# A change to a kernel

A Trainium2 kernel in raw Bass. Each change is traced through the code before it is run; then its result is given, and at the end why.

## The kernel

This version passes the check below. Parts that the changes do not touch are left out, as marked.

~~~python
import math
from contextlib import ExitStack
import concourse.bass as bass
from concourse import mybir
F32 = mybir.dt.float32
F16 = mybir.dt.float16
BF16 = mybir.dt.bfloat16
I32 = mybir.dt.int32
ALU = mybir.AluOpType
ACT = mybir.ActivationFunctionType
AX_X = mybir.AxisListType.X
SUM = bass.bass_isa.ReduceOp.add
P = 128
# ... lines 14 to 23 left out
EXP, TOPK, HID = 8, 4, 1024
HC = HID // P
SLOTS = 256
SB = SLOTS // P
BLOCKS = (TOPK * B * N + EXP * (P - 1)) // P
FULL = (BLOCKS - EXP) // SB
ETILES = FULL + BLOCKS - SB * FULL
# ... lines 31 to 34 left out
INIT_SLOTS = P
CAP = B * N
REC = 16
RING = 8
ROWS = B * N + TRASH
FLAT = XH * KEYS
FCH = -(-FLAT // P)
ROW = 2 * C
LN_EPS = 1e-5
MASKED = -1e30
XSCALE = 64.0
WTARGET = 2.0 ** 14
ROOT_BIAS = 2.0 ** 64
PER = N * B // P
HTARGET = 2.0 ** 10
LOGIT0 = 1024 - 512 - XPC * KEYS
CONST_STEPS = 25 + 3 * FCH + TOPK + EXP
IDENT_MADE, ONES_MADE = 2, 3
PIECES = 4
ROUTE_STEPS = 16
HALVES = 2
HT = TB // HALVES
KG = 4
EXPONENT = 0x7F800000
SPAN = [(c * P // KEYS, -(-min((c + 1) * P, FLAT) // KEYS)) for c in range(FCH)]
SPAN_MAX = max(b - a for a, b in SPAN)
# ... lines 61 to 67 stand in the diff
    b, i = divmod(s, TB + 1)
    return TB * b + i if 0 <= b < B and i < TB else None
def chain_tile(s, d):
    return first_tile(s - (TB + 1) - d)
# ... lines 72 to 80 stand in the diff
        return [(b, t // HT, t % HT)]
    if b == B - 1 and t < HT // 2:
        return [(b, 0, 2 * t), (b, 0, 2 * t + 1)]
    return []
def bank_uses():
    tr, sm, big = {}, {}, {}
    def use(table, *key):
        table[key] = len(table)
    for w in range(4):
        for o in range(CC):
            use(tr, "w", w, o)
    use(tr, "x", 0)
    for half in range(CC):
        use(sm, "cv", half)
    for s in range(STEPS):
        a, after = first_tile(s), first_tile(s + 1)
        c0, c1, c2, c3, c4 = (chain_tile(s, d) for d in range(5))
        b, i = divmod(s - TB - 2, TB + 1)
        if i == 0 and 0 <= b < B:
            for c in range(CC):
                use(sm, "kt", b, c)
        if c1 is not None:
            use(tr, "z", c1)
        if c0 is not None:
            use(tr, "q", c0)
        if a is not None:
# ... lines 107 to 113 left out
        if split_piece(s) is not None:
            use(sm, "nm", split_piece(s))
# ... lines 116 to 130 left out
            use(sm, "rt", c4)
        if closing(s) is not None:
            for c in range(CC):
                use(sm, "st", closing(s), c)
        for half in range(HALVES):
            b, i = divmod(s - HALF_STEPS[half], TB + 1)
            if i == 1 and 0 <= b < B:
                use(sm, "pos", b, half)
    use(sm, "cnt")
    return tr, sm, big
TR, SM, BIG = bank_uses()
BIG_ORDER = list(BIG)
def layer_kernel(nc, x, ctx, mask, Wq, bq, Wk, bk, Wv, bv, Wo, bo, ln_g, ln_b, xb, router, up, down, out):
    rows = nc.dram_tensor("token_rows", [ROWS, ROW // 2], F32, kind="Internal").ap()
    acc = nc.dram_tensor("token_sums", [ROWS, C], F32, kind="Internal").ap()
    slots = nc.dram_tensor("slot_records", [EXP * CAP, REC], I32, kind="Internal").ap()
    with ExitStack() as all_:
        def keep(name, shape, dt):
            return all_.enter_context(nc.sbuf_tensor(name, shape, dt))
        k = {
            "wu": keep("w_up", [P, EXP, 2, CC, HID], F16),
            "wd": keep("w_down", [P, EXP, 2, HC, C], F16),
            "wpow": keep("w_pow", [P, 2 * EXP], F32),
            "counted": keep("counted", [P, EXP, HT + 1], F32),
            "ident": keep("ident", [P, P], F32),
            "ones": keep("ones", [P, P], F32),
# ... lines 157 to 163 stand in the diff
def attention(nc, k, rows, acc, slots, x, ctx, mask, Wq, bq, Wk, bk, Wv, bv, Wo, bo, ln_g, ln_b, xb, router, up, down):
    st = ExitStack()
    with st:
        def sb(name, shape, dt=F32):
            return st.enter_context(nc.sbuf_tensor(name, shape, dt))
        def ps(name, shape, dt=F32):
            return st.enter_context(nc.psum_tensor(name, shape, dt))
        def sem(name):
            return st.enter_context(nc.semaphore(name))
        ident, ones, nhalf, counted = k["ident"], k["ones"], k["nhalf"], k["counted"]
        QK = sb("QK", [P, TB, 2 * C])
        V = sb("V", [P, TB, CC, P + 1])
        XA = sb("XA", [P, 2, C])
        XRES = sb("XRES", [P, 2, C])
        Z = sb("Z", [P, C])
        X1 = sb("X1", [P, 3, C])
        X2 = sb("X2", [P, 3, C])
        XR = sb("XR", [P, 2, ROW], F16)
        wqkv = sb("wqkv", [P, CC, 3 * C])
        woT = sb("woT", [P, CC, C])
        bias = sb("bias", [P, 3 * C])
        cvec = sb("cvec", [P, C])
        xT = sb("xinT", [P, CC, P])
        qT = sb("qT", [P, CC, P])
        zT = sb("zT", [P, CC, P])
        x1T = sb("x1T", [P, CC, P])
# ... lines 190 to 228 left out
        before = sb("before", [P, P])
# ... lines 230 to 240 left out
        wcl = sb("wcl", [P, 1])
        wrp = sb("wrp", [P, 1])
        wsc = sb("wsc", [P, 1])
        trans = [ps(f"trans{i}", [P, 4, P]) for i in range(2)]
        small = [ps(f"small{i}", [P, 512]) for i in range(2)]
        big = [ps(f"big{i}", [P, 1024]) for i in range(2)]
        w_nat = QK[:, :, :].rearrange("p t c -> p (t c)")[:, 0:4 * CC * C].rearrange("p (w o c) -> p w o c", w=4, o=CC)
        slots_init = k["wu"][:, 0].rearrange("p s c h -> p (s c h)").bitcast(I32).rearrange("p (s w) -> p s w", w=REC)
        zeros = k["wu"][:, 1].rearrange("p s c h -> p (s c h)").bitcast(F32)[:, 0:C]
        spare = QK[:, :, :].rearrange("p t c -> p (t c)")
        carved = [0]
        def carve(*shape):
            n = math.prod(shape)
            at = spare[:, carved[0]:carved[0] + n]
            carved[0] += n
            return at.rearrange("p (a b) -> p a b", b=shape[1]) if len(shape) == 2 else at
        steps, cmpt, tiles, endt, start, first = carve(PER), carve(EXP, PER), carve(EXP), carve(EXP), carve(EXP), carve(EXP)
        blocks, endb, startb = carve(EXP), carve(EXP), carve(EXP)
        expert_slot, iof, io, expi = carve(EXP), carve(ETILES), carve(ETILES).bitcast(I32), carve(EXP).bitcast(I32)
        past, hot, parts = carve(ETILES, EXP + 1), carve(ETILES, EXP), carve(ETILES, EXP)
        inv, fac, slot_sum, te = carve(2 * EXP), carve(3, EXP), carve(ETILES), carve(ETILES)
        made, table_step = sem("made"), sem("table_step")
        setup_loaded, setup_loaded2 = sem("setup_loaded"), sem("setup_loaded2")
        consts, zeros_ready, zeros_stored = sem("consts"), sem("zeros_ready"), sem("zeros_stored")
        slots_made, slots_cleared = sem("slots_made"), sem("slots_cleared")
        xa_loaded = [sem(f"xa_loaded{i}") for i in range(2)]
        xres_loaded = [sem(f"xres_loaded{i}") for i in range(2)]
        acc_stored = [sem(f"acc_stored{i}") for i in range(3)]
        rows_stored = [sem(f"rows_stored{i}") for i in range(2)]
        scattered = [sem(f"scattered{h}") for h in range(HALVES)]
        ctx_loaded, mask_loaded, w_loaded, vx_loaded = sem("ctx_loaded"), sem("mask_loaded"), sem("w_loaded"), sem("vx_loaded")
        tr_ready, tr_copied = sem("tr_ready"), sem("tr_copied")
        sm_ready, sm_free = sem("sm_ready"), sem("sm_free")
        big_ready, big_free = sem("big_ready"), sem("big_free")
        lnbb_ready, woT_ready = sem("lnbb_ready"), sem("woT_ready")
        mask_step, mask_ready = sem("mask_step"), sem("mask_ready")
        kv_ready, qm_ready, qs_ready, qe_ready, kmx_ready = (
            sem("kv_ready"), sem("qm_ready"), sem("qs_ready"), sem("qe_ready"), sem("kmx_ready"))
        kdown_ready, state_ready = sem("kdown_ready"), sem("state_ready")
        kdiag_ready, ks_ready, ke_ready, rst_ready = sem("kdiag_ready"), sem("ks_ready"), sem("ke_ready"), sem("rst_ready")
        rden_ready, xc_ready = sem("rden_ready"), sem("xc_ready")
        stat_ready = [sem(f"stat_ready{i}") for i in range(3)]
        mv_ready = [sem(f"mv_ready{i}") for i in range(3)]
        ve_ready = [sem(f"ve_ready{i}") for i in range(3)]
        rstd_ready = [sem(f"rstd_ready{i}") for i in range(3)]
        z_ready, x1_ready, x2_ready = sem("z_ready"), sem("x1_ready"), sem("x2_ready")
        xm_ready, xmb_ready, p_ready, xr8_ready, r2_ready = (
            sem("xm_ready"), sem("xmb_ready"), sem("p_ready"), sem("xr8_ready"), sem("r2_ready"))
        hi_ready, lo_ready = sem("hi_ready"), sem("lo_ready")
        route_step, le_shift, le_ready, counted_ready = sem("route_step"), sem("le_shift"), sem("le_ready"), sem("counted_ready")
        records_step, records_ready = sem("records_step"), sem("records_ready")
        wsq_ready, wstep, wsc_ready, whi_ready, w_split = (
            sem("wsq_ready"), sem("wstep"), sem("wsc_ready"), sem("whi_ready"), sem("w_split"))
        x_in = x.rearrange("b (t p) c -> (b t) p c", p=P)
        rows_out = rows[0:B * N, :].rearrange("(t p) r -> t p r", p=P)
        acc_out = acc[0:B * N, :].rearrange("(t p) c -> t p c", p=P)
        up_in = up.rearrange("e (c p) h -> e p c h", p=P)
        down_in = down.rearrange("e (c p) d -> e p c d", p=P)
        def tr_bank(key):
            return trans[TR[key] % 2]
        def sm_bank(key):
            return small[SM[key] % 2]
        def big_bank(key):
# ... lines 304 to 310 stand in the diff
        def _(sp):
            for w, mat in enumerate((Wq, Wk, Wv, Wo)):
                sp.dma_start(w_nat[:, w, :, :], mat.rearrange("(o p) c -> p o c", p=P)).then_inc(setup_loaded, 16)
                if w < 2:
                    sp.dma_start(XA[:, w, :], x_in[w]).then_inc(xa_loaded[w], 16)
            for w, vec in enumerate((bq, bk, bv)):
                sp.dma_start(bias[:, w * C:(w + 1) * C], vec.partition_broadcast(P)).then_inc(setup_loaded2, 16)
            sp.dma_start(cvec[:, :], bo.partition_broadcast(P)).then_inc(setup_loaded2, 16)
            sp.dma_start(bcol[:, :], xb.partition_broadcast(P)).then_inc(setup_loaded2, 16)
            sp.dma_start(gb[:, 0, :], ln_g.rearrange("(c p) -> p c", p=P), allow_slow_non_contiguous=True).then_inc(setup_loaded2, 16)
            sp.dma_start(gb[:, 1, :], ln_b.rearrange("(c p) -> p c", p=P), allow_slow_non_contiguous=True).then_inc(setup_loaded2, 16)
            sp.dma_start(rw[:, :, :], router.rearrange("(c p) e -> p c e", p=P)).then_inc(setup_loaded2, 16)
            def load_input(g):
                sp.wait_ge(tr_ready, TR["x", g - 2] + 1)
                sp.dma_start(XA[:, g % 2, :], x_in[g]).then_inc(xa_loaded[g % 2], 16)
            def load_residual(g):
                if g >= 2:
                    sp.wait_ge(sm_free, SM["wo", g - 2] + 1)
                sp.dma_start(XRES[:, g % 2, :], x_in[g]).then_inc(xres_loaded[g % 2], 16)
            def load_context(b):
                if b >= 1:
                    sp.wait_ge(sm_ready, SM["kt", b - 1, CC - 1] + 1)
                    sp.wait_ge(mask_ready, b)
                sp.dma_start(ctx_sb[:, :], ctx[b, :, 0:C]).then_inc(ctx_loaded, 16)
                sp.dma_start(mint[:, :], mask[b:b + 1, :]).then_inc(mask_loaded, 16)
            def load_values(b):
                if b == 0:
                    sp.wait_ge(consts, CONST_STEPS)
                else:
                    sp.wait_ge(sm_ready, SM["pv", TB * b - 1] + 1)
                for c, p, h, key, n in SEGMENTS:
                    sp.dma_start(vx[p:p + n, c, h - SPAN[c][0], 0:XD], ctx[b, key:key + n, C + h * XD:C + (h + 1) * XD]).then_inc(vx_loaded, 16)
            def clear_memory():
                sp.wait_ge(zeros_ready, 1)
                for j in range(SB):
                    at = slice(B * N + j * P, B * N + (j + 1) * P)
                    sp.dma_start(rows[at, :], zeros).then_inc(zeros_stored, 16)
                    sp.dma_start(acc[at, :], zeros).then_inc(zeros_stored, 16)
                sp.wait_ge(slots_made, 2)
                for i in range(EXP * CAP // (P * INIT_SLOTS)):
                    sp.dma_start(slots[i * P * INIT_SLOTS:(i + 1) * P * INIT_SLOTS, :].rearrange("(p s) w -> p s w", p=P), slots_init
                                 ).then_inc(slots_cleared, 16)
            def load_piece(n):
# ... lines 354 to 361 stand in the diff
                sp.wait_ge(x2_ready, g + 1)
                sp.dma_start(acc_out[g], X2[:, g % 3, :]).then_inc(acc_stored[g % 3], 16)
                sp.wait_ge(hi_ready, g + 1)
                sp.wait_ge(lo_ready, g + 1)
                sp.dma_start(rows_out[g], XR[:, g % 2, :].bitcast(F32)).then_inc(rows_stored[g % 2], 16)
            for s in range(STEPS):
                g = first_tile(s + 2)
                if g is not None and g >= 2:
                    load_input(g)
                g = chain_tile(s + 1, 1)
                if g is not None:
                    load_residual(g)
                b, i = divmod(s - TB, TB + 1)
                if i == 0 and 0 <= b < B:
# ... lines 376 to 385 stand in the diff
            for i in range(3):
                sp.wait_ge(acc_stored[i], 16 * len(range(i, NT, 3)))
            for i in range(2):
                sp.wait_ge(rows_stored[i], 16 * len(range(i, NT, 2)))
        @block.gpsimd
        def _(pool):
            n = [0]
            def done(ins):
                n[0] += 1
                ins.then_inc(consts, 1)
                pool.wait_ge(consts, n[0])
            done(pool.memset(ident[:, :], 0.0))
            done(pool.affine_select(out=ident[:, :], in_=ident[:, :], compare_op=ALU.not_equal, fill=1.0,
                                    base=0, pattern=[[-1, P]], channel_multiplier=1))
            done(pool.memset(ones[:, :], 1.0))
            done(pool.memset(V[:, :, :, P:P + 1], 1.0))
            pool.memset(zeros, 0.0).then_inc(zeros_ready, 1)
            done(pool.memset(slots_init[:, :, :], 0))
            pool.iota(slots_init[:, :, 0:1].rearrange("p s w -> p (s w)"), pattern=[[1, INIT_SLOTS]], base=0, channel_multiplier=INIT_SLOTS).then_inc(slots_made, 1)
            done(pool.memset(nhalf[:, :], -0.5))
            done(pool.memset(one16[:, :], 1.0))
            done(pool.memset(vx[:, :, :, :], 0.0))
            for c, (h0, h1) in enumerate(SPAN):
                col = vx[:, c, 0:h1 - h0, XD]
                done(pool.memset(col, 1.0))
                done(pool.affine_select(out=col, in_=col, compare_op=ALU.is_ge, fill=0.0, base=c * P - h0 * KEYS,
# ... lines 412 to 453 left out
            def mask_row(b):
                pool.wait_ge(mask_loaded, 16 * (b + 1))
# ... lines 456 to 467 left out
            for s in range(STEPS):
# ... lines 469 to 486 left out
                b, i = divmod(s - TB - 1, TB + 1)
                if i == 0 and 0 <= b < B:
                    mask_row(b)
                if s == STEPS - 2:
                    pool.wait_ge(tr_ready, TR["q", NT - 1] + 1)
                    pool.iota(io[:, :], pattern=[[1, ETILES]], base=0, channel_multiplier=0).then_inc(made, 1)
                    pool.iota(expi[:, :], pattern=[[CAP, EXP]], base=0, channel_multiplier=0).then_inc(made, 1)
                    pool.memset(past[:, :, 0:1], 1.0).then_inc(made, 1)
                    pool.wait_ge(made, 1)
                    pool.tensor_copy(iof[:, :], io[:, :]).then_inc(made, 1)
                    pool.wait_ge(made, 2)
                    pool.tensor_copy(expert_slot[:, :], expi[:, :]).then_inc(made, 1)
            for t in range(HT):
                scatter(B - 1, HALVES - 1, t * TOPK, TOPK)
            for half in range(HALVES):
                pool.wait_ge(scattered[half], 16 * HT * TOPK * B)
        @block.scalar
        def _(act):
            for w in range(4):
                for o in range(CC):
                    act.wait_ge(tr_ready, TR["w", w, o] + 1)
                    dst = wqkv[:, :, w * C + o * P:w * C + (o + 1) * P] if w < 3 else woT[:, :, o * P:(o + 1) * P]
                    act.activation(dst, tr_bank(("w", w, o))[:, 0:CC, :], ACT.Copy).then_inc(tr_copied, 1)
            def copy_turned(dst, kind, g, scale=1.0):
                act.wait_ge(tr_ready, TR[kind, g] + 1)
                act.activation(dst[:, :, :], tr_bank((kind, g))[:, 0:CC, :], ACT.Copy, scale=scale).then_inc(tr_copied, 1)
            def copy_probs(kind, g):
                rows_, at, n = (P, 0, 4) if kind == "pa" else (FLAT - 4 * P, 4, 1)
                act.wait_ge(tr_ready, TR[kind, g] + 1)
                if g >= 1:
                    act.wait_ge(sm_ready, SM["pv", g - 1] + 1)
                act.activation(pT[0:rows_, at:at + n, :], tr_bank((kind, g))[0:rows_, 0:n, :], ACT.Copy).then_inc(tr_copied, 1)
            def high_place(n):
                wt = (k["wu"], k["wd"])[n % 2]
                return wt[:, n // 2, 0, :, :].rearrange("p c h -> p (c h)")
            def square_sum(n):
                act.wait_ge(w_loaded, 16 * (n + 1))
                act.activation(high_place(n).bitcast(BF16), staging(n), ACT.Square, accum_out=wsq[:, 0:1]).then_inc(wsq_ready, 1)
            def split_high(n):
                act.wait_ge(wsc_ready, n + 1)
                act.activation(high_place(n), staging(n), ACT.Copy, scale=wsc[:, 0:1]).then_inc(whi_ready, 1)
            def shares(b, half):
                act.wait_ge(le_shift, HALVES * b + half + 1)
                at = slice(HT * half, HT * (half + 1))
                act.activation(le[:, at, :], le[:, at, :], ACT.Exp).then_inc(le_ready, 1)
            copy_turned(xT, "x", 0)
            for s in range(STEPS):
                a, after = first_tile(s), first_tile(s + 1)
                c0, c1, c2, c3, c4 = (chain_tile(s, d) for d in range(5))
                if c1 is not None:
                    copy_turned(zT, "z", c1)
                if c0 is not None:
                    copy_turned(qT, "q", c0)
                if a is not None:
                    act.wait_ge(big_ready, BIG["qkv", a] + 1)
                    if a >= TB:
                        act.wait_ge(sm_ready, SM["st", a // TB - 1, CC - 1] + 1)
                    src = big_bank(("qkv", a))
                    act.activation(QK[:, a % TB, C:2 * C], src[:, 0:C], ACT.Copy).then_inc(kv_ready, 1)
                    act.activation(V[:, a % TB, :, 0:P], src[:, C:2 * C].rearrange("p (c d) -> p c d", c=CC), ACT.Copy).then_inc(kv_ready, 1)
                if c2 is not None:
                    copy_turned(x1T, "x1", c2, XD ** -0.5)
                if after is not None:
                    copy_turned(xT, "x", after)
                for half in range(HALVES):
                    b, i = divmod(s - HALF_STEPS[half] - 1, TB + 1)
                    if i == 0 and 0 <= b < B:
                        shares(b, half)
# ... lines 555 to 563 stand in the diff
                b = closing(s)
                if b is not None:
                    for q in range(KG):
                        act.wait_ge(ks_ready, KG * b + q + 1)
                        at = slice(q * TB // KG, (q + 1) * TB // KG)
                        act.activation(QK[:, at, C:2 * C], QK[:, at, C:2 * C], ACT.Exp).then_inc(ke_ready, 1)
                if c4 is not None:
                    act.wait_ge(x2_ready, c4 + 1)
                    if c4 >= 2:
                        act.wait_ge(rows_stored[c4 % 2], 16 * (c4 // 2))
                    act.activation(XR[:, c4 % 2, 0:C], X2[:, c4 % 3, :], ACT.Copy, scale=XSCALE).then_inc(hi_ready, 1)
                    copy_turned(x2T, "x2", c4)
# ... lines 576 to 583 stand in the diff
                dve.wait_ge(sm_ready, SM[key] + 1)
                return sm_bank(key)
            dve.wait_ge(setup_loaded2, 16 * 8)
            dve.wait_ge(consts, ONES_MADE)
            for c in range(CC):
                dve.tensor_scalar(kdiag[:, c, :], ones[:, :], gb[:, 1, c:c + 1], None, ALU.mult).then_inc(lnbb_ready, 1)
            for c in range(CC):
                cv = small_wait(("cv", c))
                dve.tensor_tensor(cvec[:, c * P:(c + 1) * P], cv[:, 0:P], cvec[:, c * P:(c + 1) * P], ALU.add).then_inc(sm_free, 1)
            for c in range(CC):
                dve.tensor_scalar(woT[:, c, :], woT[:, c, :], gb[:, 0, c:c + 1], None, ALU.mult).then_inc(woT_ready, 1)
            def scale(n):
                at = k["wpow"][:, n:n + 1]
                norm2 = small_wait(("nm", n))
                dve.tensor_scalar(wcl[:, :], norm2[:, 0:1], 1e-30, None, ALU.max).then_inc(sm_free, 1)
                dve.wait_ge(sm_free, SM["nm", n] + 1)
                dve.tensor_scalar(wcl[:, :].bitcast(I32), wcl[:, :].bitcast(I32), 1, EXPONENT, ALU.logical_shift_right, ALU.bitwise_and).then_inc(wstep, 1)
                dve.wait_ge(wstep, 3 * n + 1)
                dve.tensor_scalar(at, wcl[:, :], ROOT_BIAS, None, ALU.mult).then_inc(wstep, 1)
                dve.wait_ge(wstep, 3 * n + 2)
                dve.reciprocal(wrp[:, :], at).then_inc(wstep, 1)
                dve.wait_ge(wstep, 3 * n + 3)
                dve.tensor_scalar(wsc[:, :], wrp[:, :], WTARGET, None, ALU.mult).then_inc(wsc_ready, 1)
            def split_low(n):
                wt = (k["wu"], k["wd"])[n % 2]
                at = wt[:, n // 2, :, :, :].rearrange("p s c h -> p s (c h)")
                dve.wait_ge(whi_ready, n + 1)
                dve.scalar_tensor_tensor(out=at[:, 1, :], in0=staging(n), scalar=wsc[:, 0:1], in1=at[:, 0, :],
                                         op0=ALU.mult, op1=ALU.subtract).then_inc(w_split, 1)
            def sums(kind, g, src):
                dve.bn_stats(stat[:, kind, g % 2, :], src).then_inc(stat_ready[kind], 1)
# ... lines 615 to 625 left out
            def take_qkv(g):
                i = g % TB
                src = big_bank(("qkv", g))
                dve.wait_ge(big_ready, BIG["qkv", g] + 1)
                dve.tensor_tensor(QK[:, i, 0:C], src[:, 2 * C:3 * C], bias[:, 0:C], ALU.add).then_inc(big_free, 1)
# ... lines 631 to 641 left out
            def key_maximum(b):
# ... lines 643 to 645 left out
                for c in range(CC):
                    dve.tensor_scalar(kdiag[:, c, :], ident[:, :], km2[:, c:c + 1], None, ALU.mult).then_inc(kdiag_ready, 1)
# ... lines 648 to 725 left out
            def tile_tables():
# ... lines 727 to 747 left out
                done(dve.tensor_reduce(tiles[:, :], cmpt[:, :, 1:PER:2], AX_X, ALU.add))
                done(dve.tensor_tensor_scan(endt[:, :], ones[:, 0:EXP], tiles[:, :], 0.0, ALU.mult, ALU.add))
                done(dve.tensor_tensor(start[:, :], endt[:, :], tiles[:, :], ALU.subtract))
                done(dve.tensor_scalar(endt[:, :], endt[:, :], float(FULL), None, ALU.min))
                done(dve.tensor_scalar(start[:, :], start[:, :], float(FULL), None, ALU.min))
                done(dve.tensor_tensor(tiles[:, :], endt[:, :], start[:, :], ALU.subtract))
                done(dve.scalar_tensor_tensor(out=blocks[:, :], in0=tiles[:, :], scalar=-float(SB), in1=blocks[:, :], op0=ALU.mult, op1=ALU.add))
                done(dve.tensor_tensor_scan(endb[:, :], ones[:, 0:EXP], blocks[:, :], 0.0, ALU.mult, ALU.add))
                done(dve.tensor_tensor(startb[:, :], endb[:, :], blocks[:, :], ALU.subtract))
                done(dve.tensor_tensor(past[:, 0:FULL, 1:EXP + 1], iof[:, 0:FULL].unsqueeze(2).to_broadcast([P, FULL, EXP]),
                                       endt[:, :].unsqueeze(1).to_broadcast([P, FULL, EXP]), ALU.is_ge))
                done(dve.tensor_tensor(past[:, FULL:ETILES, 1:EXP + 1], iof[:, 0:ETILES - FULL].unsqueeze(2).to_broadcast([P, ETILES - FULL, EXP]),
                                       endb[:, :].unsqueeze(1).to_broadcast([P, ETILES - FULL, EXP]), ALU.is_ge))
                done(dve.tensor_reduce(te[:, :], past[:, :, 1:EXP], AX_X, ALU.add))
                done(dve.tensor_tensor(hot[:, :, :], past[:, :, 0:EXP], past[:, :, 1:EXP + 1], ALU.subtract))
                done(dve.scalar_tensor_tensor(out=first[:, :], in0=start[:, :], scalar=-float(SLOTS), in1=expert_slot[:, :], op0=ALU.mult, op1=ALU.add))
                done(dve.scalar_tensor_tensor(out=expert_slot[:, :], in0=tiles[:, :], scalar=float(SLOTS), in1=expert_slot[:, :], op0=ALU.mult, op1=ALU.add))
                done(dve.scalar_tensor_tensor(out=expert_slot[:, :], in0=startb[:, :], scalar=-float(P), in1=expert_slot[:, :], op0=ALU.mult, op1=ALU.add))
                for at, base, size in ((slice(0, FULL), first, SLOTS), (slice(FULL, ETILES), expert_slot, P)):
                    n_at = at.stop - at.start
                    done(dve.tensor_tensor(parts[:, at, :], hot[:, at, :], base[:, :].unsqueeze(1).to_broadcast([P, n_at, EXP]), ALU.mult))
                    done(dve.tensor_reduce(slot_sum[:, at], parts[:, at, :], AX_X, ALU.add))
                    done(dve.scalar_tensor_tensor(out=k["tile_slot"][:, at], in0=iof[:, 0:n_at], scalar=float(size), in1=slot_sum[:, at], op0=ALU.mult, op1=ALU.add))
                done(dve.tensor_copy(k["tile_expert"][:, :], te[:, :]))
                for f, dst in enumerate((k["up_scale"], k["h_scale"], k["y_scale"])):
                    done(dve.tensor_tensor(parts[:, :, :], hot[:, :, :], fac[:, f, :].unsqueeze(1).to_broadcast([P, ETILES, EXP]), ALU.mult))
                    done(dve.tensor_reduce(dst[:, :], parts[:, :, :], AX_X, ALU.add))
# ... lines 775 to 782 stand in the diff
                    key_blocks(b)
                if s == TB:
                    dve.wait_ge(consts, CONST_STEPS)
                if close is not None:
                    key_maximum(close)
                if c4 is not None:
                    moments(2, c4)
                if a is not None:
                    take_qkv(a)
                if piece is not None:
                    scale(piece)
                if c0 is not None:
                    o = small_wait(("out", c0))[:, 0:CC * (P + HPC)].rearrange("p (c m) -> p c m", c=CC)
                    rd = rden[:, c0 % 2, :].rearrange("p (c h) -> p c h", c=CC)
                    dve.reciprocal(rd, o[:, :, P:P + HPC]).then_inc(rden_ready, 1)
                if c0 is not None:
                    dve.wait_ge(rden_ready, c0 + 1)
                    dve.tensor_tensor(Z[:, :].rearrange("p (c h d) -> p c h d", c=CC, h=HPC),
                                      o[:, :, 0:P].rearrange("p c (h d) -> p c h d", h=HPC),
                                      rd.unsqueeze(3).to_broadcast([P, CC, HPC, LD]), ALU.mult).then_inc(sm_free, 1)
                if c1 is not None:
                    y = small_wait(("wo", c1))
                    dve.wait_ge(xc_ready, c1 + 1)
                    if c1 >= 3:
                        dve.wait_ge(r2_ready, c1 - 2)
                    dve.tensor_tensor(X1[:, c1 % 3, :], y[:, 0:C], XRES[:, c1 % 2, :], ALU.add).then_inc(sm_free, 1)
                if c0 is not None:
# ... lines 810 to 843 left out
                if c4 is not None:
                    dve.wait_ge(hi_ready, c4 + 1)
                    dve.wait_ge(x2_ready, c4 + 1)
                    dve.scalar_tensor_tensor(out=XR[:, c4 % 2, C:2 * C], in0=X2[:, c4 % 3, :], scalar=XSCALE, in1=XR[:, c4 % 2, 0:C],
                                             op0=ALU.mult, op1=ALU.subtract).then_inc(lo_ready, 1)
                if c3 is not None:
                    dve.wait_ge(xr8_ready, c3 + 1)
                    if c3 >= 3:
                        dve.wait_ge(acc_stored[c3 % 3], 16 * (c3 // 3))
                    dve.tensor_tensor(X2[:, c3 % 3, :].rearrange("p (h d) -> p h d", h=XH), o[:, :, 0:XD],
                                      xr8[:, c3 % 2, :].unsqueeze(2).to_broadcast([P, XH, XD]), ALU.mult).then_inc(sm_free, 1)
                if c4 is not None:
                    lg8 = small_wait(("rt", c4))
                    dve.tensor_copy(L[:, c4 % TB, :], lg8[:, 0:EXP]).then_inc(sm_free, 1)
                if close is not None:
                    build_state(close)
                if piece is not None:
                    split_low(piece)
                for half in range(HALVES):
                    b, i = divmod(s - HALF_STEPS[half], TB + 1)
                    if i == 0 and 0 <= b < B:
                        choose(b, half)
                    if i == 1 and 0 <= b < B:
                        gates(b, half)
                if c3 is not None:
                    dve.wait_ge(r2_ready, c3 + 1)
# ... lines 870 to 877 stand in the diff
        @block.tensor
        def _(pe):
            def turn_into(key):
                pe.wait_ge(tr_copied, TR[key] - 1)
                return tr_bank(key)
            def turn(kind, g, src):
                dst = turn_into((kind, g))
                for c in range(CC):
                    ins = pe.transpose(dst[:, c, :], src[:, c * P:(c + 1) * P], ident[:, :])
                ins.then_inc(tr_ready, 1)
            def small_into(key):
                pe.wait_ge(sm_free, SM[key] - 1)
                return sm_bank(key)
            def big_into(key):
                if BIG[key] >= 2:
                    pe.wait_ge(big_free, BIG[key] - 1)
                    kind, g = BIG_ORDER[BIG[key] - 2]
                    if kind == "qkv":
                        pe.wait_ge(kv_ready, 2 * (g + 1))
                return big_bank(key)
            pe.wait_ge(consts, IDENT_MADE)
            pe.wait_ge(setup_loaded, 16 * 4)
            for w in range(4):
                for o in range(CC):
                    use = TR["w", w, o]
                    if use >= 2:
                        pe.wait_ge(tr_copied, use - 1)
                    for c in range(CC):
                        ins = pe.transpose(trans[use % 2][:, c, :], w_nat[:, w, o, c * P:(c + 1) * P], ident[:, :])
# ... lines 907 to 916 left out
            for s in range(STEPS):
                a, after = first_tile(s), first_tile(s + 1)
                c0, c1, c2, c3, c4 = (chain_tile(s, d) for d in range(5))
                close = closing(s)
                b, i = divmod(s - TB - 2, TB + 1)
                if i == 0 and 0 <= b < B:
                    pe.wait_ge(ctx_loaded, 16 * (b + 1))
                    for c in range(CC):
                        pe.transpose(small_into(("kt", b, c))[:, 0:KEYS], ctx_sb[:, c * P:(c + 1) * P], ident[0:KEYS, 0:KEYS]).then_inc(sm_ready, 1)
                if c1 is not None:
                    pe.wait_ge(z_ready, c1 + 1)
                    turn("z", c1, Z[:, :])
                if c0 is not None:
                    pe.wait_ge(qe_ready, c0 + 1)
                    turn("q", c0, QK[:, c0 % TB, 0:C])
                if a is not None:
                    pe.wait_ge(tr_copied, TR["x", a] + 1)
                    dst = big_into(("qkv", a))
                    for c in range(CC):
                        pe.matmul(dst[:, 0:2 * C], xT[:, c, :], wqkv[:, c, C:3 * C], start=(c == 0), stop=(c == CC - 1))
                    for c in range(CC):
                        ins = pe.matmul(dst[:, 2 * C:3 * C], xT[:, c, :], wqkv[:, c, 0:C], start=(c == 0), stop=(c == CC - 1))
                    ins.then_inc(big_ready, 1)
                if close is not None:
                    pe.wait_ge(kmx_ready, TB * (close + 1))
                    dst = small_into(("km", close))
# ... lines 943 to 950 stand in the diff
                    pe.wait_ge(x1_ready, c2 + 1)
                    turn("x1", c2, X1[:, c2 % 3, :])
                if after is not None:
                    pe.wait_ge(xa_loaded[after % 2], 16 * (after // 2 + 1))
                    turn("x", after, XA[:, after % 2, :])
                if c0 is not None:
                    pe.wait_ge(tr_copied, TR["q", c0] + 1)
                    if c0 % TB == 0:
                        pe.wait_ge(state_ready, CC * (c0 // TB + 1))
                    dst = small_into(("out", c0))
                    for c in range(CC):
                        ins = pe.matmul(dst[:, c * (P + HPC):(c + 1) * (P + HPC)], qT[:, c, :], state[:, c, :], start=True, stop=True)
                    ins.then_inc(sm_ready, 1)
                if c1 is not None:
                    pe.wait_ge(tr_copied, TR["z", c1] + 1)
                    if c1 == 0:
                        pe.wait_ge(woT_ready, CC)
                    dst = small_into(("wo", c1))
                    for c in range(CC):
                        ins = pe.matmul(dst[:, 0:C], zT[:, c, :], woT[:, c, :], start=(c == 0), stop=(c == CC - 1))
                    ins.then_inc(sm_ready, 1)
                if c3 is not None:
                    pe.wait_ge(p_ready, c3 + 1)
                    flat = pr[:, :, :].rearrange("p h k -> p (h k)")
                    for kind, chunks in (("pa", range(4)), ("pb", range(4, FCH))):
                        dst = turn_into((kind, c3))
                        for c in chunks:
                            n = min(P, FLAT - c * P)
                            ins = pe.transpose(dst[0:n, c % 4, :], flat[:, c * P:c * P + n], ident[:, :])
# ... lines 980 to 995 left out
                if c3 is not None:
                    pe.wait_ge(tr_copied, TR["pb", c3] + 1)
                    if c3 % TB == 0:
                        pe.wait_ge(vx_loaded, 16 * len(SEGMENTS) * (c3 // TB + 1))
# ... lines 1000 to 1025 left out
                for half in range(HALVES):
                    b, i = divmod(s - HALF_STEPS[half], TB + 1)
# ... lines 1028 to 1033 left out
def experts(nc, k, rows, acc, slots, out):
    st = ExitStack()
    with st:
        def sb(name, shape, dt=F32):
            return st.enter_context(nc.sbuf_tensor(name, shape, dt))
        def ps(name, shape, dt=F32):
            return st.enter_context(nc.psum_tensor(name, shape, dt))
        def sem(name):
            return st.enter_context(nc.semaphore(name))
        rec = sb("rec", [P, RING, SB, REC], I32)
        xg = sb("xg", [P, 2, SB, ROW // 2])
        xT = sb("xT", [P, 2, 2 * CC, SLOTS], F16)
        h = sb("h", [P, UBANKS, GRP * SLOTS])
        hh = sb("hh", [P, 2, HC, SLOTS], F16)
        hl = sb("hl", [P, 2, HC, SLOTS], F16)
# ... lines 1049 to 1094 left out
        def _(sp):
# ... lines 1096 to 1100 left out
            def turned_rows(t):
# ... lines 1102 to 1104 left out
                for j in range(parts(t)):
                    sp.dma_start_transpose(xT[:, t % 2, :, j * P:(j + 1) * P], xg[:, t % 2, j, :].bitcast(F16)).then_inc(xt_loaded[t % 2], 16)
            for t in range(4):
                records(t)
            for t in range(ETILES):
                turned_rows(t)
                if t + 4 < ETILES:
                    records(t + 4)
            for t in (ETILES - 2, ETILES - 1):
# ... lines 1114 to 1122 left out
        def _(pool):
# ... lines 1124 to 1141 left out
            for t in range(3, ETILES):
                gather(t)
                result(t - 3)
            for t in range(ETILES - 3, ETILES):
# ... lines 1146 to 1157 left out
        def _(pe):
# ... lines 1159 to 1175 left out
            def down_products(t, e):
                pe.wait_ge(hl_ready, groups_to(t))
                w = k["wd"][:, bass.ds(e, 1), :, :, :].rearrange("p e s c d -> p (e s) c d")
# ... lines 1179 to 1190 left out
            for t in range(1, ETILES):
# ... lines 1192 to 1195 left out
            down_products(ETILES - 1, before)
        @block.scalar
        def _(act):
# ... lines 1199 to 1213 left out
            for t in range(1, ETILES):
                gelus(t)
                results(t - 1)
            results(ETILES - 1)
# ... lines 1218 to 1222 left out
        def _(dve):
            def gates(t):
# ... lines 1225 to 1227 left out
                dve.tensor_scalar(gate[:, t % 2, 0:parts(t)], rec[:, t % RING, 0:parts(t), 1].bitcast(F32), k["y_scale"][:, t:t + 1], None, ALU.mult).then_inc(gate_ready, 1)
            def halves(t):
                if t >= 2:
                    dve.wait_ge(down_ready, parts_to(t - 2))
                for g, use in enumerate(groups(t)):
# ... lines 1233 to 1236 left out
                    dve.tensor_scalar(hi, hf, k["h_scale"][:, t:t + 1], None, ALU.mult).then_inc(hh_ready, 1)
                    dve.wait_ge(hh_ready, use + 1)
                    dve.scalar_tensor_tensor(out=lo, in0=hf, scalar=k["h_scale"][:, t:t + 1], in1=hi, op0=ALU.mult, op1=ALU.subtract).then_inc(hl_ready, 1)
# ... lines 1240 to 1242 left out
            for t in range(1, ETILES):
                halves(t)
                if t + 1 < ETILES:
# ... lines 1246 to 1267 left out
def kernel(**inputs):
# ... lines 1269 to 1274 left out
    for name in _INS:
        a = _np.ascontiguousarray(inputs[name])
        arrays[f"in_{name}_dram"] = a
        args.append(nc.dram_tensor(f"in_{name}_dram", a.shape, _mybir.dt.from_np(a.dtype), kind="ExternalInput").ap())
    for i, (shape, dtype) in enumerate(_OUTS):
        dt = _mybir.dt.from_np(_np.dtype(dtype))
        args.append(nc.dram_tensor(f"out_{i}_dram", shape, dt, kind="ExternalOutput").ap())
# ... lines 1282 to 1284 left out
~~~

## The check

Each version is built for the chip and then run in the instruction-level simulator with its race detector on. The run must end, and the outputs must be finite and agree with the reference within bounds. A version can fail by a data race, a semaphore race, a deadlock, NaN or inf, wrong values, a read of memory that it has not written, or a refusal by the build. The simulator fills memory that was never written with NaN and refuses most reads of bytes that still belong to an earlier tile. The race detector takes semaphore waits and drains, with what follows from them, as order. Queue order serves between TensorE's matmuls and transposes, except in the row-tile case below; on another engine it does not order a compute instruction's write after an earlier compute instruction's read, whatever the distance. It also counts as data races, when nothing orders them, two engines on one PSUM bank and 32-partition quadrant, reads included; two matmuls from different row tiles of one tiling mode into one bank and quadrant; and two Pool instructions in which different Q7 cores both read or both write the same 16 partitions, the cores being counted from each operand's start partition. A wait on an engine's compute instruction covers its earlier compute instructions. Most reads of SBUF or PSUM bytes last written under another tensor's name are refused, padding included.

## Change 1, to the kernel above

~~~diff
--- before.py
+++ after.py
@@ -61,7 +61,7 @@
 SEGMENTS = [(c, max(c * P, h * KEYS) - c * P, h, max(c * P, h * KEYS) - h * KEYS,
              min((c + 1) * P, (h + 1) * KEYS) - max(c * P, h * KEYS))
             for c in range(FCH) for h in range(*SPAN[c])]
-FIRST_PIECE = 12
+PIECE_STEPS = [2, 3, 4, 5, 6, 7, 8, 9, 12, 16, 20, 24, 28, 32, 36, 40]
 HALF_STEPS = [TB + 4 + HT * (half + 1) for half in range(HALVES)]
 STEPS = (TB + 1) * (B - 1) + HALF_STEPS[1] + 2
 def first_tile(s):
@@ -72,9 +72,10 @@
 def closing(s):
     b, i = divmod(s, TB + 1)
     return b if b < B and i == TB else None
+def square_piece(s):
+    return PIECE_STEPS.index(s) if s in PIECE_STEPS else None
 def split_piece(s):
-    n, odd = divmod(s - FIRST_PIECE, 2)
-    return n if odd == 1 and 0 <= n < 2 * EXP else None
+    return square_piece(s - 1)
 def record_sends(s):
     b, t = divmod(s - HALF_STEPS[0] - 2, TB + 1)
     if 0 <= b < B - 1 and t < TB:
@@ -157,7 +158,7 @@
             "nhalf": keep("nhalf", [P, TB], F32),
         }
         for name, shape, dt in (("tile_expert", [P, ETILES], I32), ("tile_slot", [P, ETILES], I32), ("up_scale", [P, ETILES], F32),
-                                ("h_scale", [P, ETILES], F32), ("y_scale", [P, ETILES], F32), ("ident16", [P, P], F16)):
+                                ("h_scale", [P, ETILES], F32), ("y_scale", [P, ETILES], F32)):
             k[name] = keep(name, shape, dt)
         attention(nc, k, rows, acc, slots, x, ctx, mask, Wq, bq, Wk, bk, Wv, bv, Wo, bo, ln_g, ln_b, xb, router, up, down)
         experts(nc, k, rows, acc, slots, out)
@@ -304,7 +305,7 @@
             return big[BIG[key] % 2]
         def staging(n):
             if n < 2 * EXP - 1:
-                return k["wd"][:, EXP - 1].rearrange("p s c h -> p (s c h)").bitcast(F32)
+                return k["wd"][:, EXP - 1 - (n % 2 if n < 2 * EXP - 4 else 0)].rearrange("p s c h -> p (s c h)").bitcast(F32)
             return V[:, :, :, :].rearrange("p t c m -> p (t c m)")[:, 0:CC * HID]
         block = st.enter_context(nc.Block())
         @block.sync
@@ -354,8 +355,8 @@
                 if n == 0:
                     sp.wait_ge(zeros_stored, 16 * 2 * SB)
                     sp.wait_ge(slots_cleared, 16 * (EXP * CAP // (P * INIT_SLOTS)))
-                else:
-                    sp.wait_ge(w_split, n)
+                elif n >= 2:
+                    sp.wait_ge(w_split, n - 1 if n < 2 * EXP - 4 else n)
                 src = (up_in, down_in)[n % 2][n // 2]
                 sp.dma_start(staging(n).rearrange("p (c h) -> p c h", c=src.shape[1]), src).then_inc(w_loaded, 16)
             def store_tile(g):
@@ -376,10 +377,11 @@
                     load_context(b)
                 if i == 2 and 0 <= b < B:
                     load_values(b)
-                if s == 3:
+                if s == 0:
                     clear_memory()
-                if (s + 1 - FIRST_PIECE) % 2 == 0 and 0 <= (s + 1 - FIRST_PIECE) // 2 < 2 * EXP:
-                    load_piece((s + 1 - FIRST_PIECE) // 2)
+                for n in range(2 * EXP):
+                    if s == max(PIECE_STEPS[n] - 1, 0 if n < 2 else PIECE_STEPS[n - 2] + 2):
+                        load_piece(n)
                 g = chain_tile(s, 4)
                 if g is not None:
                     store_tile(g)
@@ -555,9 +557,8 @@
                 if a is not None:
                     act.wait_ge(qs_ready, a + 1)
                     act.activation(QK[:, a % TB, 0:C], QK[:, a % TB, 0:C], ACT.Exp).then_inc(qe_ready, 1)
-                n, odd = divmod(s - FIRST_PIECE, 2)
-                if odd == 1 and 0 <= n < 2 * EXP:
-                    split_high(n)
+                if split_piece(s) is not None:
+                    split_high(split_piece(s))
                 if c3 is not None:
                     copy_probs("pa", c3)
                     copy_probs("pb", c3)
@@ -576,8 +577,8 @@
                 if c2 is not None:
                     act.wait_ge(big_free, BIG["lg", c2] + 1)
                     act.activation(pr[:, :, :], pr[:, :, :], ACT.Exp).then_inc(p_ready, 1)
-                if odd == 0 and 0 <= n < 2 * EXP:
-                    square_sum(n)
+                if square_piece(s) is not None:
+                    square_sum(square_piece(s))
         @block.vector
         def _(dve):
             def small_wait(key):
@@ -775,8 +776,7 @@
             for s in range(STEPS):
                 a = first_tile(s)
                 c0, c1, c2, c3, c4 = (chain_tile(s, d) for d in range(5))
-                n, odd = divmod(s - FIRST_PIECE, 2)
-                piece = n if odd == 1 and 0 <= n < 2 * EXP else None
+                piece = split_piece(s)
                 close = closing(s)
                 b, i = divmod(s - TB - 2, TB + 1)
                 if i == 0 and 0 <= b < B:
@@ -870,8 +870,7 @@
                     sums(2, c3, X2[:, c3 % 3, :])
                 if s == STEPS - 1:
                     tile_tables()
-                if s == 2:
-                    dve.tensor_copy(k["ident16"][:, :], ident[:, :])
+                if s == 0:
                     dve.wait_ge(slots_made, 1)
                     ids = slots_init[:, :, 0:1].rearrange("p s w -> p (s w)")
                     dve.tensor_scalar(ids, ids, TRASH - 1, B * N, ALU.bitwise_and, ALU.bitwise_or).then_inc(slots_made, 1)
@@ -943,8 +942,8 @@
                     for c in range(CC):
                         ins = pe.transpose(dst[:, c * P:(c + 1) * P], kmx[:, c * P:(c + 1) * P], ident[:, :])
                     ins.then_inc(sm_ready, 1)
-                n, odd = divmod(s - FIRST_PIECE, 2)
-                if odd == 1 and 0 <= n < 2 * EXP:
+                n = split_piece(s)
+                if n is not None:
                     pe.wait_ge(wsq_ready, n + 1)
                     pe.matmul(small_into(("nm", n))[:, 0:1], ones[:, :], wsq[:, 0:1], start=True, stop=True).then_inc(sm_ready, 1)
                 if c2 is not None:
~~~

### Trace

1. Hunks in diff order.
- `PIECE_STEPS` replaces `FIRST_PIECE`: squares at steps 2..9, 12, 16, ..., 40.
- `square_piece` is new; `split_piece(s)` is now `square_piece(s - 1)`, so splits come at 3..10, 13, 17, ..., 41. It feeds the "nm" keys of `SM`.
- `ident16` is removed from the kept tensors.
- `staging(n)` alternates `wd[7]` (even n) and `wd[6]` (odd n) below n = 12. It is `wd[7]` for 12..14 and `V` for 15.
- `load_piece`: n = 1 has no wait; n = 2..11 wait for `w_split >= n - 1`; from 12 on the wait is `w_split >= n`. All increment `w_loaded`.
- SP loop: `clear_memory` moves from step 3 to step 0, and pieces load at `max(PIECE_STEPS[n]-1, PIECE_STEPS[n-2]+2)`.
- Scalar: `split_high` and `square_sum` use the new schedule.
- Vector: `piece` comes from `split_piece`; the `ident16` copy is gone; the `ids` edit moves to s == 0.
- Tensor: the "nm" matmul uses `split_piece`.

2. Load schedule. n=0 loads at SP step 1, n=1 at 2, n=2 at max(3,4)=4, n=3 at max(4,5)=5, n=7 at max(8,9)=9, n=8 at max(11,10)=11, n=12 at 27, n=15 at 39. Squares are at 2, 3, 4, 5, 9, 12, 28, 40. No load comes in a later step than its square.

3. Does moving `clear_memory` to step 0 deadlock? SP waits for `slots_made >= 2`. Pool gives the first count in its setup and Vector the second at the end of its step 0. Vector step 0 needs tile 0's "qkv", built from `XA[0]`, the weights and the biases, all issued by SP before its loop. PE's `after` tile 1 uses `XA[1]`, also issued early. The only SP wait before it, in `load_input(2)`, is for the transpose of tile 0. No cycle appears. Pool's memset of `slots_init` is waited for by `done` before the iota, and the iota by Vector's wait, so contents stay ordered.

4. Could pieces overwrite the fill sources? `slots_init` is `wu[:,0]` and `zeros` is in `wu[:,1]`. Piece 0's square is the first write there, behind `w_loaded`, and `load_piece(0)` waits for all `zeros_stored` and `slots_cleared`. That relies on the square really waiting for load 0 or a later SP instruction; load 1 is issued after the same SP wait, so either satisfies it.

5. Staging reuse. n=2 writes `wd[7]` after `w_split >= 1`, so piece 0 is split. n=3 writes `wd[6]` after `w_split >= 2`. n=10 waits for 9 (pieces 0..8) and reuses piece 8's place. n=12 waits for 12, n=13 for 13; the square of 13 uses `wd[6,0]`, last staged by piece 11, which is split by then. n=14 waits for 14. n=15 waits for 15 and goes to `V`; the final square puts its scratch in `wd[7,0]` after piece 14's split. TB and B are in left-out lines, so `V`'s last state read relative to step 39 cannot be numbered from print, though the load was at step 41 before. No overlap is shown among the staging places.

6. Small tensors with consecutive pieces. `scale(n+1)` writes `wsc` after `split_low(n)` read it on Vector. Before that write stands `dve.wait_ge(wstep, 3 * n + 3)` for the new piece, a wait on a Vector instruction issued after `split_low(n)`, so it covers it. `square_sum(n+1)` rewrites `wsq` at the end of the step in which `split_high(n)` waited for `wsc_ready`, which follows PE's read. Both hold. The PE "nm" place between "km" and "x1" is unchanged, and `bank_uses` calls the same function.

7. `w_loaded` has one semaphore for all pieces. Can two loads be in flight? In the previous code `load_piece(n)` waited for `w_split >= n`, so load n-1 had been consumed. Now the first trips are:
- SP step 1: load 0 into `wd[7]`, +16 on `w_loaded`.
- SP step 2: `load_input(4)` waits for `tr_ready` of ("x", 2), done by PE in step 1. Load 1 then goes to `wd[6]`, +16 on `w_loaded`, with no wait of its own.
- Scalar step 2, at its end: `act.wait_ge(w_loaded, 16 * (n + 1))` with n=0, that is 16.

8. Does anything make load 0 complete before load 1 starts adding? The first consumer of load 0 is that Scalar wait at the end of step 2. PE's transpose of x 2 in step 1 needs `XA[0]`'s second load and Scalar's step-0/1 copies at most, none of them behind `w_loaded`. The `zeros_stored` and `slots_cleared` waits precede load 0. So both loads can be in flight together.

9. Does SP queue order help? The Trainium skill's DMA page says completion is not FIFO per issuing engine, that each DMA's 16 increments come from engines finishing independently, and that two DMAs in flight on one semaphore can let a wait pass before the earlier one has landed. Value 16 may be, say, 10 from load 0 and 6 from load 1. Scalar would then read `staging(0)` = `wd[7]` with part of load 0 missing. The wait for 16 can thus be met by different increments.

10. Middle trip: load 2 waits only for `w_split >= 1`, which proves load 0, not load 1. With load 1 in flight, load 2 can help meet the wait for 32. The same repeats to n=11; for n=8, load at 11 waits for `w_split >= 7`, proving pieces 0..6. From n=12 on, the wait for n restores one load at a time. The underlying unordered access to `staging` is a consequence of this.

11. `ident16`: no printed line in `experts` reads it; left-out lines are not judged. Its removed copy carried no increment, so no wait depended on it. `kept` space only shrinks.

12. Ranking: schedule, banks, staging places and the clear at step 0 hold in print. The fault is shared counting on `w_loaded`, met at the first piece on every schedule as a missing order between load 1's increments and the wait for 16. The forecast is a semaphore race, with a data race report on `wd` as the less likely label.

Verdict before the run: it fails with a semaphore race (chance of passing: 6 in 100).

### Result

The version failed with a semaphore race.

~~~text
SemaphoreRace: Activation (I-1642) waits for semaphore $122 w_loaded >= 16, which can be met by SP (I-80) (incremented it to 16) and also by SP (I-83) (incremented it to 32): on hardware the wait may pass after either.
~~~

## Trying a fix

Steps 7 to 10 found it: Activation (I-1642) is `square_sum(0)` waiting for 16; SP (I-80) is load 0, reaching 16, and SP (I-83) is load 1, reaching 32. Each staging parity needs its own count, which keeps the overlap that an added wait would remove.

~~~diff
--- before.py
+++ after.py
@@ -270,5 +270,6 @@
         rows_stored = [sem(f"rows_stored{i}") for i in range(2)]
         scattered = [sem(f"scattered{h}") for h in range(HALVES)]
-        ctx_loaded, mask_loaded, w_loaded, vx_loaded = sem("ctx_loaded"), sem("mask_loaded"), sem("w_loaded"), sem("vx_loaded")
+        ctx_loaded, mask_loaded, vx_loaded = sem("ctx_loaded"), sem("mask_loaded"), sem("vx_loaded")
+        w_loaded = [sem(f"w_loaded{i}") for i in range(2)]
         tr_ready, tr_copied = sem("tr_ready"), sem("tr_copied")
         sm_ready, sm_free = sem("sm_ready"), sem("sm_free")
@@ -359,5 +360,5 @@
                     sp.wait_ge(w_split, n - 1 if n < 2 * EXP - 4 else n)
                 src = (up_in, down_in)[n % 2][n // 2]
-                sp.dma_start(staging(n).rearrange("p (c h) -> p c h", c=src.shape[1]), src).then_inc(w_loaded, 16)
+                sp.dma_start(staging(n).rearrange("p (c h) -> p c h", c=src.shape[1]), src).then_inc(w_loaded[n % 2], 16)
             def store_tile(g):
                 sp.wait_ge(x2_ready, g + 1)
@@ -523,5 +524,5 @@
                 return wt[:, n // 2, 0, :, :].rearrange("p c h -> p (c h)")
             def square_sum(n):
-                act.wait_ge(w_loaded, 16 * (n + 1))
+                act.wait_ge(w_loaded[n % 2], 16 * (n // 2 + 1))
                 act.activation(high_place(n).bitcast(BF16), staging(n), ACT.Square, accum_out=wsq[:, 0:1]).then_inc(wsq_ready, 1)
             def split_high(n):
~~~

Load n and load n-2 now share a semaphore, and load n waits for at least `w_split >= n - 1`, which follows the square's wait for load n-2. No later increment can therefore meet an earlier wait. Each parity counts to 128. The patch costs one more semaphore. A left-out use of `w_loaded`, or a fault hidden behind this one around `V` or the early clear, is the remaining risk. Chance of passing: 88 in 100.

The patched version passed the check.

The run confirms that the patched version passes the check; it was not run on a chip. The patch cures the fault: loads n and n-2 share a semaphore, and load n follows `w_split >= n - 1` or more. No order is added, so load 1 still needs no wait, and no part of the change is given up. One more semaphore is spent. The printed code shows no other place to mend.

## Why change 1 failed

The deciding rule is on the Trainium skill's DMA page: the 16 increments come from engines finishing independently, so two DMAs in flight on one semaphore can fill the count before the first has landed. A chip would be harmed: Activation could square stale bytes of `staging(0)`. Before the change, `w_split >= n` in front of every load after the first kept one load outstanding.

The trace in hindsight. The forecast was right, and by the real cause. Steps 7 to 9 decided it. Step 10 overreaches with "The same repeats to n=11". It holds to n=7, but for n=8 at step 11 `load_input` may already wait for an input tile that PE turns in step 10 after its wait for `wsq_ready` 8, so load 7 has landed. Whether that input load occurs, and which tile it waits for, depends on TB, which is left out; no run shows those later pairs. Step 5's `V` doubt rested on left-out sizes; the pass of the patched version shows no fault there in the simulator.

To carry over. When a DMA prefetch is deepened from one buffer to two, and each load is still waited for by itself, check every wait against the later loads on its semaphore. Each later increment must be ordered after the wait, or after the increments that the wait counted. One semaphore per buffer gives this where a buffer's next load follows the wait for its last one. A shared semaphore also serves where the only wait is for the full count of all the loads in flight.
